# New layout for the one-hot tiles of the MoE row-list build, with the index over choice and tile innermost and pre-expanded comparison tables

A Trainium2 kernel in raw Bass, reviewed for correctness before it was run.

## The reference

~~~python
import numpy as np
import jax
import jax.numpy as jnp
def _softmax(x, axis=-1):
    return jax.nn.softmax(x, axis=axis)
def _gelu(x):
    return jax.nn.gelu(x, approximate=True)
def _silu(x):
    return jax.nn.silu(x)
def _sigmoid(x):
    return jax.nn.sigmoid(x)
def _layernorm(x, axis=-1, eps=1e-05):
    m = jnp.mean(x, axis=axis, keepdims=True)
    v = jnp.var(x, axis=axis, keepdims=True)
    return (x - m) / jnp.sqrt(v + eps)
def _scatter_add(tgt, idx, src, axis=0):
    return tgt.at[idx].add(src)
def _segment_sum(src, seg, n):
    return jax.ops.segment_sum(src, seg, n)
kernel_name = 'mk_macaron_d2_jaxref_r8_f5cf4f'
def setup_inputs(seed: int=0):
    np.random.seed(seed)
    _w = jnp.asarray
    def _L0_attn_setup():
        import jax, jax.numpy as jnp
        import numpy as np
        B, S, E = (4, 256, 128)
        H, KVH = (16, 4)
        D = E // H
        QL, KVL = (64, 32)
        ROPE_BASE = 10000.0
        def _rope(x):
            d = x.shape[-1]
            inv_freq = 1.0 / ROPE_BASE ** (jnp.arange(0, d, 2, dtype=jnp.float32) / d)
            t = jnp.arange(x.shape[1], dtype=jnp.float32)
            freqs = jnp.outer(t, inv_freq)
            cos = jnp.cos(freqs)[None, :, None, :].astype(x.dtype)
            sin = jnp.sin(freqs)[None, :, None, :].astype(x.dtype)
            x1, x2 = (x[..., ::2], x[..., 1::2])
            r1 = x1 * cos - x2 * sin
            r2 = x1 * sin + x2 * cos
            return jnp.stack([r1, r2], axis=-1).reshape(x.shape)
        key = jax.random.key(seed)
        ks = jax.random.split(key, 7)
        s = 0.02
        return {'x': jax.random.normal(ks[0], (B, S, E), dtype=jnp.float32), 'Wqa': jax.random.normal(ks[1], (E, QL), dtype=jnp.float32) * s, 'Wqb': jax.random.normal(ks[2], (QL, E), dtype=jnp.float32) * s, 'Wkva': jax.random.normal(ks[3], (E, KVL), dtype=jnp.float32) * s, 'Wkvb': jax.random.normal(ks[4], (KVL, KVH * D * 2), dtype=jnp.float32) * s, 'Wout': jax.random.normal(ks[5], (E, E), dtype=jnp.float32) * s, 'bout': jax.random.normal(ks[6], (E,), dtype=jnp.float32) * s}
    _L0_attn_in = _L0_attn_setup()
    def _L0_ffn_setup():
        import jax, jax.numpy as jnp
        import numpy as np
        BLOCK = 16
        _GRID = jnp.array([0.0, 0.5, 1.0, 1.5, 2.0, 3.0, 4.0, 6.0], dtype=jnp.float32)
        _MID = jnp.array([0.25, 0.75, 1.25, 1.75, 2.5, 3.5, 5.0], dtype=jnp.float32)
        def fp4_quant_dequant(x):
            shape = x.shape
            xb = x.reshape(shape[:-1] + (shape[-1] // BLOCK, BLOCK))
            scale = jnp.max(jnp.abs(xb), axis=-1, keepdims=True) / 6.0
            scale = jnp.maximum(scale, jnp.float32(1e-12))
            xn = xb / scale
            idx = jnp.searchsorted(_MID, jnp.abs(xn))
            q = _GRID[idx] * jnp.sign(xn) * scale
            return q.reshape(shape)
        def fp4_linear(x, w):
            xq = fp4_quant_dequant(x)
            wq = fp4_quant_dequant(w)
            return jnp.einsum('bsk,nk->bsn', xq, wq)
        key = jax.random.key(seed)
        k1, k2, k3, k4 = jax.random.split(key, 4)
        H, I = (128, 352)
        x = jax.random.normal(k1, (4, 512, H), dtype=jnp.float32)
        w_gate = jax.random.normal(k2, (I, H), dtype=jnp.float32) * 0.02
        w_up = jax.random.normal(k3, (I, H), dtype=jnp.float32) * 0.02
        w_down = jax.random.normal(k4, (H, I), dtype=jnp.float32) * 0.02
        return {'x': x, 'w_gate': w_gate, 'w_up': w_up, 'w_down': w_down}
    _L0_ffn_in = _L0_ffn_setup()
    def _L1_attn_setup():
        import jax, jax.numpy as jnp
        import numpy as np
        D_MODEL = 128
        NHEAD = 16
        WIN = 128
        key = jax.random.key(seed)
        k0, k1, k2 = jax.random.split(key, 3)
        B, S = (4, 512)
        x = jax.random.normal(k0, (B, S, D_MODEL), dtype=jnp.float32)
        Wqkv = jax.random.normal(k1, (D_MODEL, 3 * D_MODEL), dtype=jnp.float32) * 0.02
        bqkv = jnp.zeros((3 * D_MODEL,), dtype=jnp.float32)
        Wout = jax.random.normal(k2, (D_MODEL, D_MODEL), dtype=jnp.float32) * 0.02
        bout = jnp.zeros((D_MODEL,), dtype=jnp.float32)
        return {'x': x, 'Wqkv': Wqkv, 'bqkv': bqkv, 'Wout': Wout, 'bout': bout}
    _L1_attn_in = _L1_attn_setup()
    def _L1_ffn_setup():
        import jax, jax.numpy as jnp
        import numpy as np
        D_MODEL = 128
        D_FF = 512
        N_EXPERTS = 8
        TOP_K = 2
        B, T = (4, 256)
        key = jax.random.key(seed)
        ks = jax.random.split(key, 5)
        x = jax.random.normal(ks[0], (B, T, D_MODEL), dtype=jnp.float32)
        def lin(k, shape, fan_in):
            return jax.random.normal(k, shape, dtype=jnp.float32) / np.float32(np.sqrt(fan_in))
        return {'x': x, 'router_w': lin(ks[1], (N_EXPERTS, D_MODEL), D_MODEL), 'w_gate': lin(ks[2], (N_EXPERTS, D_MODEL, D_FF), D_MODEL), 'w_up': lin(ks[3], (N_EXPERTS, D_MODEL, D_FF), D_MODEL), 'w_down': lin(ks[4], (N_EXPERTS, D_FF, D_MODEL), D_FF)}
    _L1_ffn_in = _L1_ffn_setup()
    _d = {'L0_attn_x': _L0_attn_in['x'], 'L0_attn_Wqa': _L0_attn_in['Wqa'], 'L0_attn_Wqb': _L0_attn_in['Wqb'], 'L0_attn_Wkva': _L0_attn_in['Wkva'], 'L0_attn_Wkvb': _L0_attn_in['Wkvb'], 'L0_attn_Wout': _L0_attn_in['Wout'], 'L0_attn_bout': _L0_attn_in['bout'], 'L0_ffn_w_gate': _L0_ffn_in['w_gate'], 'L0_ffn_w_up': _L0_ffn_in['w_up'], 'L0_ffn_w_down': _L0_ffn_in['w_down'], 'L1_attn_Wqkv': _L1_attn_in['Wqkv'], 'L1_attn_bqkv': _L1_attn_in['bqkv'], 'L1_attn_Wout': _L1_attn_in['Wout'], 'L1_attn_bout': _L1_attn_in['bout'], 'L1_ffn_router_w': _L1_ffn_in['router_w'], 'L1_ffn_w_gate': _L1_ffn_in['w_gate'], 'L1_ffn_w_up': _L1_ffn_in['w_up'], 'L1_ffn_w_down': _L1_ffn_in['w_down']}
    _x0 = _d['L0_attn_x']
    _d['L0_attn_x'] = jax.random.normal(jax.random.fold_in(jax.random.key(seed), 1), (16, 256, 128), dtype=_x0.dtype)
    del _x0
    return _d
def reference(L0_attn_x, L0_attn_Wqa, L0_attn_Wqb, L0_attn_Wkva, L0_attn_Wkvb, L0_attn_Wout, L0_attn_bout, L0_ffn_w_gate, L0_ffn_w_up, L0_ffn_w_down, L1_attn_Wqkv, L1_attn_bqkv, L1_attn_Wout, L1_attn_bout, L1_ffn_router_w, L1_ffn_w_gate, L1_ffn_w_up, L1_ffn_w_down):
    def _L0_attn_ref(x, Wqa, Wqb, Wkva, Wkvb, Wout, bout):
        import jax, jax.numpy as jnp
        import numpy as np
        B, S, E = (4, 256, 128)
        H, KVH = (16, 4)
        D = E // H
        QL, KVL = (64, 32)
        ROPE_BASE = 10000.0
        def _rope(x):
            d = x.shape[-1]
            inv_freq = 1.0 / ROPE_BASE ** (jnp.arange(0, d, 2, dtype=jnp.float32) / d)
            t = jnp.arange(x.shape[1], dtype=jnp.float32)
            freqs = jnp.outer(t, inv_freq)
            cos = jnp.cos(freqs)[None, :, None, :].astype(x.dtype)
            sin = jnp.sin(freqs)[None, :, None, :].astype(x.dtype)
            x1, x2 = (x[..., ::2], x[..., 1::2])
            r1 = x1 * cos - x2 * sin
            r2 = x1 * sin + x2 * cos
            return jnp.stack([r1, r2], axis=-1).reshape(x.shape)
        b, s, _ = x.shape
        scale = D ** (-0.5)
        q = (x @ Wqa @ Wqb).reshape(b, s, H, D)
        kv = (x @ Wkva @ Wkvb).reshape(b, s, KVH, D, 2)
        k, v = (kv[..., 0], kv[..., 1])
        q = _rope(q)
        k = _rope(k)
        g = H // KVH
        k = jnp.repeat(k, g, axis=2)
        v = jnp.repeat(v, g, axis=2)
        scores = jnp.einsum('bqhd,bkhd->bhqk', q, k) * scale
        causal = jnp.triu(jnp.ones((s, s), dtype=bool), k=1)
        scores = jnp.where(causal[None, None], -jnp.inf, scores)
        w = jax.nn.softmax(scores, axis=-1)
        out = jnp.einsum('bhqk,bkhd->bqhd', w, v).reshape(b, s, E)
        return out @ Wout + bout
    def _L0_ffn_ref(x, w_gate, w_up, w_down):
        import jax, jax.numpy as jnp
        import numpy as np
        BLOCK = 16
        _GRID = jnp.array([0.0, 0.5, 1.0, 1.5, 2.0, 3.0, 4.0, 6.0], dtype=jnp.float32)
        _MID = jnp.array([0.25, 0.75, 1.25, 1.75, 2.5, 3.5, 5.0], dtype=jnp.float32)
        def fp4_quant_dequant(x):
            shape = x.shape
            xb = x.reshape(shape[:-1] + (shape[-1] // BLOCK, BLOCK))
            scale = jnp.max(jnp.abs(xb), axis=-1, keepdims=True) / 6.0
            scale = jnp.maximum(scale, jnp.float32(1e-12))
            xn = xb / scale
            idx = jnp.searchsorted(_MID, jnp.abs(xn))
            q = _GRID[idx] * jnp.sign(xn) * scale
            return q.reshape(shape)
        def fp4_linear(x, w):
            xq = fp4_quant_dequant(x)
            wq = fp4_quant_dequant(w)
            return jnp.einsum('bsk,nk->bsn', xq, wq)
        gate = fp4_linear(x, w_gate)
        y = fp4_linear(x, w_up)
        h = jax.nn.silu(gate) * y
        return fp4_linear(h, w_down)
    def _L1_attn_ref(x, Wqkv, bqkv, Wout, bout):
        import jax, jax.numpy as jnp
        import numpy as np
        D_MODEL = 128
        NHEAD = 16
        WIN = 128
        B, S, dm = x.shape
        H, W = (NHEAD, WIN)
        Dh = dm // H
        nb = S // W
        qkv = (x @ Wqkv + bqkv).reshape(B, S, 3, H, Dh)
        q = qkv[:, :, 0].transpose(0, 2, 1, 3)
        k = qkv[:, :, 1].transpose(0, 2, 1, 3)
        v = qkv[:, :, 2].transpose(0, 2, 1, 3)
        qb = q.reshape(B, H, nb, W, Dh)
        kb = k.reshape(B, H, nb, W, Dh)
        vb = v.reshape(B, H, nb, W, Dh)
        kp = jnp.pad(kb, ((0, 0), (0, 0), (1, 1), (0, 0), (0, 0)))
        vp = jnp.pad(vb, ((0, 0), (0, 0), (1, 1), (0, 0), (0, 0)))
        kwin = jnp.concatenate([kp[:, :, :-2], kp[:, :, 1:-1], kp[:, :, 2:]], axis=3)
        vwin = jnp.concatenate([vp[:, :, :-2], vp[:, :, 1:-1], vp[:, :, 2:]], axis=3)
        scale = jnp.float32(1.0 / np.sqrt(dm))
        scores = jnp.einsum('bhnqd,bhnkd->bhnqk', qb, kwin) * scale
        n = jnp.arange(nb)[:, None, None]
        i = jnp.arange(W)[None, :, None]
        j = jnp.arange(3 * W)[None, None, :]
        qpos = n * W + i
        kpos = n * W - W + j
        mask = (jnp.abs(kpos - qpos) <= W) & (kpos >= 0) & (kpos < S)
        scores = jnp.where(mask[None, None], scores, jnp.float32(-1e+30))
        attn = jax.nn.softmax(scores, axis=-1)
        out = jnp.einsum('bhnqk,bhnkd->bhnqd', attn, vwin)
        out = out.reshape(B, H, S, Dh).transpose(0, 2, 1, 3).reshape(B, S, dm)
        return out @ Wout + bout
    def _L1_ffn_ref(x, router_w, w_gate, w_up, w_down):
        import jax, jax.numpy as jnp
        import numpy as np
        D_MODEL = 128
        D_FF = 512
        N_EXPERTS = 8
        TOP_K = 2
        B, T = (4, 256)
        Bx, Tx, D = x.shape
        xf = x.reshape(-1, D)
        logits = xf @ router_w.T
        scores = jax.nn.softmax(logits, axis=-1)
        topk_scores, topk_ids = jax.lax.top_k(scores, TOP_K)
        topk_scores = topk_scores / topk_scores.sum(-1, keepdims=True)
        cw = (jax.nn.one_hot(topk_ids, N_EXPERTS, dtype=xf.dtype) * topk_scores[..., None]).sum(1)
        def body(acc, inputs):
            wg, wu, wd, w = inputs
            h = jax.nn.silu(xf @ wg) * (xf @ wu)
            acc = acc + w[:, None] * (h @ wd)
            return (acc, None)
        out, _ = jax.lax.scan(body, jnp.zeros_like(xf), (w_gate, w_up, w_down, cw.T))
        return out.reshape(Bx, Tx, D)
    x = L0_attn_x
    x = x + 0.5 * _L0_ffn_ref(_layernorm(x, axis=-1), L0_ffn_w_gate, L0_ffn_w_up, L0_ffn_w_down)
    x = x + _L0_attn_ref(_layernorm(x, axis=-1), L0_attn_Wqa, L0_attn_Wqb, L0_attn_Wkva, L0_attn_Wkvb, L0_attn_Wout, L0_attn_bout)
    x = x + 0.5 * _L0_ffn_ref(_layernorm(x, axis=-1), L0_ffn_w_gate, L0_ffn_w_up, L0_ffn_w_down)
    x = x + 0.5 * _L1_ffn_ref(_layernorm(x, axis=-1), L1_ffn_router_w, L1_ffn_w_gate, L1_ffn_w_up, L1_ffn_w_down)
    x = x + _L1_attn_ref(_layernorm(x, axis=-1), L1_attn_Wqkv, L1_attn_bqkv, L1_attn_Wout, L1_attn_bout)
    x = x + 0.5 * _L1_ffn_ref(_layernorm(x, axis=-1), L1_ffn_router_w, L1_ffn_w_gate, L1_ffn_w_up, L1_ffn_w_down)
    return x
_drawn_inputs = setup_inputs
def setup_inputs(seed=0):
    import zlib
    import numpy as np
    out = dict(_drawn_inputs(seed))
    spreads = {'L1_attn_bqkv': (0.0, 0.617), 'L1_attn_bout': (0.0, 0.1)}
    factors = {'L0_attn_Wqa': 8.0,
     'L0_attn_Wqb': 8.0,
     'L0_attn_Wkva': 8.0,
     'L0_attn_Wkvb': 8.0,
     'L0_attn_Wout': 8.0,
     'L1_attn_Wqkv': 5.836,
     'L0_attn_bout': 3.635,
     'L0_ffn_w_gate': 3.505,
     'L0_ffn_w_up': 3.429,
     'L0_ffn_w_down': 3.329}
    for name, (base, spread) in spreads.items():
        noise = np.random.default_rng([zlib.crc32(name.encode()), seed]).standard_normal(out[name].shape)
        drawn = base * np.exp(spread * noise) if base else spread * noise
        out[name] = jnp.asarray(drawn.astype(out[name].dtype))
    for name, factor in factors.items():
        out[name] = (out[name] * factor).astype(out[name].dtype)
    return out
~~~

## The kernel before

This version passed the check below.

Parts that the change does not touch are left out, as marked.

~~~python
from contextlib import ExitStack
import numpy as np
import concourse.bass as bass
from concourse import mybir
F32 = mybir.dt.float32
BF16 = mybir.dt.bfloat16
I32 = mybir.dt.int32
ALU = mybir.AluOpType
ACT = mybir.ActivationFunctionType
AX = mybir.AxisListType
P = 128
D = 128
B, S = 16, 256
NT = B * S // P
EPS = 1e-5
I0 = 352
BLK = 16
NBX, NBH = D // BLK, I0 // BLK
HC = [(0, 128), (128, 128), (256, 96)]
EXPO, HALF = 0x7F800000, 0x00400000
BINADE, BASE = 2.0 ** 23 / 12, 2.0 ** 23 * 2 / 3
MAGIC = 1.5 * 2.0 ** 22
NUDGE = 1.0 - 2.0 ** -22
H, DH = 16, 8
SL = 64
QL, KVL = 64, 32
NEG = -1e30
NE, FF = 8, 512
FC = FF // P
GT = 4
NG = NT // GT
RING = 4
NS = 72
UN = 24
TABLES = P + 2 * P + 3 * 384
NL = NS + RING
assert NS % UN == 0 and UN % RING == 0 and NS >= (2 * NT * P + NE * (P - 1)) // P
CR = 2
ROUND = 1.5 * 2.0 ** 23
def ds(start, n):
    return slice(start, start + n) if isinstance(start, int) else bass.ds(start, n)
class Chain:
    def __init__(self, eng, sem):
        self.eng, self.sem, self.base, self.n = eng, sem, 0, 0
    def did(self, ins):
        ins.then_inc(self.sem, 1)
        self.n += 1
    def settle(self):
        self.wait_ge(self.sem, self.base + self.n)
    def wait_ge(self, sem, value):
# ... lines 51 to 57 left out
    def leave(self, passes):
        assert self.n == self.per_pass, (self.n, self.per_pass)
        self.base, self.n = self.start + passes * self.per_pass, 0
def quantise(nc, ch, src, t, cols, free=None, read=None):
    c = slice(*cols)
    b = slice(cols[0] // BLK, cols[1] // BLK)
# ... lines 64 to 92 left out
QD = 6
def dequantise(nc, out, t, cols, minus, done):
# ... lines 95 to 97 left out
    q = t["mg"][:, c]
    nc.gpsimd.tensor_tensor(q, t["xn"][:, c], t["mg"][:, c], ALU.subtract).then_inc(minus[0], 1)
    nc.gpsimd.wait_ge(*minus)
    nc.gpsimd.tensor_tensor(out[:, c].rearrange("p (n k) -> p n k", k=BLK), q.rearrange("p (n k) -> p n k", k=BLK),
                            t["scale"][:, b].unsqueeze(2).broadcast_to([P, nb, BLK]), ALU.mult).then_inc(done, 1)
class Stats:
    def __init__(self, k):
# ... lines 105 to 107 left out
        self.ready = k.sem("statistics_ready")
    def vector(self, eng, ch, phase):
        k, v = self.k, self.k.nc.vector
        me, ve, mo, vo = (k.bn[:, :, c] for c in (1, 2, 4, 5))
# ... lines 112 to 125 left out
    def scalar(self, eng, phase):
        k = self.k
        eng.wait_ge(self.var, phase + 1)
        k.nc.scalar.activation(k.std[:, :], k.veps[:, :], ACT.Sqrt).then_inc(self.std, 1)
def bn_stats(k, tile):
    return k.nc.vector.bn_stats(k.bn[:, ds(tile, 1), :], k.X[:, ds(tile, 1), :])
def normalise(k, tile, out):
    return k.nc.vector.tensor_scalar(out, k.X[:, ds(tile, 1), :], k.mean[:, ds(tile, 1)],
                                     k.rstd[:, ds(tile, 1)], ALU.subtract, ALU.mult)
class Ffn:
    N = NT // 2
    STEPS, FIRST = N + 5, 4
    HID = 2 * D
# ... lines 139 to 159 left out
    def later(self, i, n=1):
        return self.run or not isinstance(i, int) or i >= n
    def walk(self, eng, fn, ch=None, per=0):
        for z in range(self.FIRST):
            fn(z, z % 2)
# ... lines 165 to 172 left out
        for z in range(self.FIRST + 2 * passes, self.STEPS):
            fn(z, z % 2)
    def vector(self, eng, ch):
        k, v = self.k, self.k.nc.vector
        x0, q0, HID = self.x0, self.q0, self.HID
# ... lines 178 to 200 left out
        def fn(z, p):
# ... lines 202 to 205 left out
            if self.has(z) or self.has(z - 2):
# ... lines 207 to 209 left out
                ch.run(v.scalar_tensor_tensor(xn, mg, BASE, xn, ALU.add, ALU.add))
                v.scalar_tensor_tensor(mg, mg, BASE, xn, ALU.add, ALU.subtract).then_inc(self.s_rounded, 1)
            if self.has(z - 1):
                eng.wait_ge(self.s_silu, x0 + z)
# ... lines 214 to 216 left out
    def add(self, eng, i):
        k, v = self.k, self.k.nc.vector
        eng.wait_ge(self.s_y_ps, self.x0 + i + 1)
        v.scalar_tensor_tensor(k.X[:, ds(2 * i, 2), :], k.PS[:, 7, 0:256].rearrange("p (a b) -> p a b", a=2),
                               0.5, k.X[:, ds(2 * i, 2), :], ALU.mult, ALU.add).then_inc(self.s_added, 1)
        eng.wait_ge(self.s_added, self.x0 + i + 1)
        for j in range(2):
# ... lines 224 to 285 left out
    def scalar(self, eng):
# ... lines 287 to 306 left out
        def fn(z, p):
            if self.has(z):
                eng.wait_ge(self.s_xqT_ps, x0 + z + 1)
                if self.later(z):
                    eng.wait_ge(self.s_gu_ps, x0 + z)
                s.activation(k.xqT[:, :], k.PS[:, 4, 0:256], ACT.Copy).then_inc(self.s_xqT, 1)
                if not isinstance(z, int) or z + 2 < self.N:
                    eng.wait_ge(self.s_xn_read, q0 + z + 1)
# ... lines 315 to 321 left out
            if self.has(z - 2):
# ... lines 323 to 325 left out
                s.activation(k.hqT[:, :, 0:2, :].rearrange("p a b c -> p a (b c)"), k.PS[:, 5:7, 0:256], ACT.Copy)
                s.activation(k.hqT[0:96, :, 2, :], k.PS[0:96, 5:7, 256:384], ACT.Copy).then_inc(self.s_hqT, 1)
        self.walk(eng, fn)
class Attention:
# ... lines 330 to 374 left out
    LOW_ORDER = [(2, "split", 1), (5, "s", 7), (3, "nat", 2), (5, "pv", 2), (3, "nat", 3), (3, "nat", 4),
# ... lines 376 to 380 left out
    FULL_ORDER = [(5, "back"), (5, "norm"), (4, "s", 2), (3, "nat", 6), (3, "nat", 7), (4, "s", 3), (5, "oT"),
# ... lines 382 to 386 left out
    BUFFERED = ("xT", "proj", "s", "nat", "back")
    SMALL = ("low", "mT", "oT", "y")
    STEPS, FIRST, PASSES = B + 5, 7, 3
# ... lines 390 to 394 left out
    def users(self, t, names):
        for stage, name, *arg in self.ORDER:
            if name in names and (name != "low" or self.low):
                if not isinstance(t, int) or 0 <= t - stage - self.b0 < B:
                    yield name, arg[0] if arg else 0, t - stage
    def walk(self, eng, fn, ch=None, per=0):
        turn = 0
        def step(t, phase):
# ... lines 403 to 457 left out
    def tensor(self, eng):
        k, t = self.k, self.k.nc.tensor
        KP = self.KP
# ... lines 461 to 558 left out
    def scalar(self, eng):
        k, s = self.k, self.k.nc.scalar
        def fn(name, a, b, p):
            if name == "xT":
                eng.wait_ge(self.s_xnT_ps, b + 1)
                if self.later(b):
                    eng.wait_ge(self.s_low_ps if self.low else self.s_proj_ps, b)
                s.activation(k.xnT[:, :], k.PS[:, self.bank, 0:S], ACT.Copy).then_inc(self.s_xnT, 1)
            elif name == "low" and self.low:
                eng.wait_ge(self.s_low_ps, b + 1)
                if self.later(b):
                    eng.wait_ge(self.s_proj_ps, b)
                s.activation(k.low[:, :], k.PS[0:QL + KVL, 1, 0:S], ACT.Copy).then_inc(self.s_low, 1)
            elif name == "proj":
                eng.wait_ge(self.s_proj_ps, b + 1)
# ... lines 574 to 577 left out
                s.activation(k.r0[:, :, 0:self.W], k.PS[:, self.bank:self.bank + 2, 0:self.W],
                             ACT.Copy).then_inc(self.s_r, 1)
            elif name == "mT":
                eng.wait_ge(self.s_mT_ps, b + 1)
                if self.later(b, self.b0 + 1):
                    eng.wait_ge(self.s_mput, 64 * (b - self.b0))
                s.activation(k.mrow[:, :], k.PS[0:32, 1, 0:P].bitcast(BF16), ACT.Copy).then_inc(self.s_mrow, 1)
            elif name == "s":
                eng.wait_ge(self.s_s_ps, 8 * b + a + 1)
# ... lines 587 to 591 left out
            elif name == "evac":
# ... lines 593 to 595 left out
                s.activation(k.heads[:, 2 * a:2 * a + 2, :], k.PS[:, 0, :].rearrange("p (g t) -> p g t", g=2),
                             ACT.Copy).then_inc(self.s_heads, 1)
            elif name == "oT":
                eng.wait_ge(self.s_oT_ps, b + 1)
                if self.later(b):
                    eng.wait_ge(self.s_y_ps, b)
                s.activation(k.oT[:, :], k.PS[:, 1, 0:S], ACT.Copy).then_inc(self.s_oT, 1)
        self.walk(eng, fn)
    def vector(self, eng, ch):
        k, v = self.k, self.k.nc.vector
        low, n = self.low, H + self.KH
# ... lines 607 to 611 left out
        def fn(name, a, b, p):
# ... lines 613 to 646 left out
            elif name == "split":
                ch.run(v.tensor_copy(qs[:, :, 3:6:2, :], dq.unsqueeze(2).broadcast_to([P, 2 * H, 2, DH])))
                v.tensor_tensor(qs[:, :, 4, :], dq, qs[:, :, 3, :], ALU.subtract).then_inc(self.s_split_q, 1)
            elif name == "nat":
                if a == 0 and self.later(b):
# ... lines 652 to 661 left out
            elif name == "max":
# ... lines 663 to 671 left out
                v.scalar_tensor_tensor(mh[:, :, 1, :], m, -1.0, mh[:, :, 0, :], ALU.mult,
                                       ALU.subtract).then_inc(self.s_m, 1)
            elif name == "norm":
                eng.wait_ge(self.s_back_ps, b + 1)
# ... lines 676 to 679 left out
                v.tensor_tensor(k.o[:, :, :].rearrange("p a (h c) -> p (a h) c", c=DH), o[:, :, 0:DH],
                                k.den[:, :].unsqueeze(2).broadcast_to([P, 2 * H, DH]), ALU.mult).then_inc(self.s_o, 1)
            elif name == "add":
                eng.wait_ge(self.s_y_ps, b + 1)
# ... lines 684 to 689 left out
    def gpsimd(self, eng, ch):
        k, g = self.k, self.k.nc.gpsimd
        KH, GV = self.KH, self.GV
# ... lines 693 to 704 left out
        def fn(name, a, b, p):
            if name == "split" and a == 0:
# ... lines 707 to 718 left out
                ch.settle()
                g.tensor_tensor(ks[:, :, :, 1, :], dk, ks[:, :, :, 0, :], ALU.subtract).then_inc(self.s_split_k, 1)
            elif name == "stk" and a == 0:
                eng.wait_ge(self.s_r, b + 1)
# ... lines 723 to 754 left out
class Moe:
    def __init__(self, k, name, run, last):
# ... lines 757 to 786 left out
        self.ld0, self.st0 = run * 16 * (NS // RING + 1), run * 16 * (NS // RING)
        self.ga0 = run * 16 * (NG // RING)
        self.s_ld = [k.sem(f"moe_loaded_{i}") for i in range(RING)]
        self.s_st = [k.sem(f"moe_stored_{i}") for i in range(RING)]
        self.s_ga = [k.sem(f"moe_gathered_{i}") for i in range(RING)]
    def tensor(self, eng):
# ... lines 793 to 804 left out
            last.then_inc(self.s_lgT_ps, 1)
        def back(r):
            eng.wait_ge(self.s_lgT, r + 1)
            for j in range(GT):
                last = t.transpose(k.PS[:, 4 + 3 * r, j * P:(j + 1) * P], k.lgT[:, r, j * P:(j + 1) * P], k.ident[:, :])
            last.then_inc(self.s_lg_ps, 1)
        for g in range(5):
            transposes(g)
        logits(0)
        for g in range(5, NG):
            transposes(g)
        back(0)
        logits(1)
        back(1)
        eng.wait_ge(self.s_mask, 1)
        t.matmul(k.PS[:, 5, 0:NT * NE], k.before[:, :], k.chosen[:, :], start=True, stop=True)
        t.matmul(k.PS[:, 6, 0:NT * NE], k.onesb[:, :], k.chosen[:, :], start=True, stop=True).then_inc(self.s_rank_ps, 1)
        for g in range(NG):
            eng.wait_ge(self.s_hot, g + 1)
            eng.wait_ge(self.s_part, g + 1)
            for i in range(2 * GT):
                last = t.matmul(k.PS[:, 7, 0:2 * NL], k.hotb[:, g % 2, i, :], k.hota[:, g % 2, i, :],
                                start=g + i == 0, stop=g == NG - 1 and i == 2 * GT - 1, skip_group_check=True)
            last.then_inc(self.s_list_ps, 1)
        eng.sem_inc(self.s_y_ps, CR)
        eng.wait_ge(self.s_eid, 1)
        def expert(n):
            return t.value_load(k.eid[0:1, ds(n, 1)], min_val=0, max_val=NE - 1)
        def xT(n, r, before, back):
            eng.wait_ge(self.s_ld[r], self.ld0 + 16 * before + 16)
            if back:
                eng.wait_ge(self.s_xT, n - 1)
            t.transpose(k.PS[:, 7 * (r % 2), 0:P], k.xs[:, r, 0:D], k.ident[:, :]).then_inc(self.s_xT_ps, 1)
        def up(n, p, w):
            if w == 0:
                eng.wait_ge(self.s_xT, n + 1)
                eng.wait_ge(self.s_wst, n + 1)
                eng.wait_ge(self.s_silu, n - 1 + CR)
            else:
                eng.wait_ge(self.s_h, n - 1 + CR)
            for c in range(FC):
                last = t.matmul(k.PS[:, 1 + 2 * p + w, c * P:(c + 1) * P],
                                k.wst[:, 1 - p, w, c * P:(c + 1) * P], k.xTs[:, p, :],
# ... lines 848 to 853 left out
        with eng.Fori(0, NS // UN) as m:
            e = expert(UN * m)
            for u in range(UN):
# ... lines 857 to 859 left out
                xT(i + 2, (u + 2) % RING, UN // RING * m + (u + 2) // RING, True)
                e1 = expert(i + 1) if u + 1 < UN else None
                eng.wait_ge(self.s_h, i + 1 + CR)
                eng.wait_ge(self.s_y, i + CR)
                for c in range(FC):
                    last = t.matmul(k.PS[:, 6, 0:D], k.hs[:, p, c * P:(c + 1) * P], k.wdn[:, ds(e, 1), c, :].squeeze(1),
                                    start=c == 0, stop=c == FC - 1)
                last.then_inc(self.s_y_ps, 1)
                e = e1
    def scalar(self, eng):
        k, s = self.k, self.k.nc.scalar
        for g in range(NG):
            eng.wait_ge(self.s_xnT_ps, g + 1)
            if g >= 4:
                eng.wait_ge(self.s_lgT_ps, 1)
            s.activation(k.xnTg[g % 4], k.PS[:, g % 4, :], ACT.Copy).then_inc(self.s_xnT, 1)
            if g % 4 == 3:
                eng.wait_ge(self.s_lgT_ps, g // 4 + 1)
                s.activation(k.lgT[:, g // 4, :], k.PS[:, 5 + g // 4, :], ACT.Copy).then_inc(self.s_lgT, 1)
        eng.wait_ge(self.s_lg, 1)
        s.activation(k.ex[:, :, :], k.lg[:, :, :], ACT.Exp).then_inc(self.s_e, 1)
        for g in range(NG):
            eng.wait_ge(self.s_eq, g + 1)
            if g >= 2:
                eng.wait_ge(self.s_list_ps, g - 1)
            for r in range(2):
                rows = slice(r * GT, r * GT + GT)
                last = s.activation(k.hota[:, g % 2, rows, NL:2 * NL], k.eqa[:, g % 2, rows, :], ACT.Copy,
                                    scale=k.lists[:, P + NL + r:P + NL + r + 1])
            last.then_inc(self.s_part, 1)
        eng.sem_inc(self.s_silu, CR)
        def weights(n, p, back):
            e = s.value_load(k.eid[0:1, ds(n, 1)], min_val=0, max_val=NE - 1)
            if back:
                eng.wait_ge(self.s_up_ps, n - 1)
            s.activation(k.wst[:, 1 - p, :, :], k.wgu[:, :, ds(e, 1), :].squeeze(2), ACT.Copy).then_inc(self.s_wst, 1)
        def xT(n, p, back):
            eng.wait_ge(self.s_xT_ps, n + 1)
            if back:
                eng.wait_ge(self.s_up_ps, n - 1)
            s.activation(k.xTs[:, p, :], k.PS[:, 7 * p, 0:P], ACT.Copy).then_inc(self.s_xT, 1)
        def silu(n, p):
            eng.wait_ge(self.s_gate_ps, n + 1)
            eng.wait_ge(self.s_h, n - 1 + CR)
            s.activation(k.sgs[:, p, :], k.PS[:, 1 + 2 * p, :], ACT.Silu).then_inc(self.s_silu, 1)
        eng.wait_ge(self.s_eid, 1)
        weights(0, 0, False)
        eng.wait_ge(self.s_list_ps, NG)
        weights(1, 1, False)
        xT(0, 0, False)
        xT(1, 1, False)
        silu(0, 0)
        with eng.Fori(0, NS // RING) as m:
            for u in range(RING):
                i, p = RING * m + u, u % 2
                weights(i + 2, p, True)
                silu(i + 1, 1 - p)
                xT(i + 2, p, True)
        for g in range(NG):
            eng.wait_ge(self.s_ga[g % RING], self.ga0 + 16 * (g // RING) + 16)
            for j in range(GT):
                for r in range(2):
                    y, t = k.yr[:, g % RING, j, r, :], g * GT + j
                    last = s.activation(y, y, ACT.Copy, scale=k.wt[:, r, t:t + 1])
            last.then_inc(self.s_scaled, 1)
    def vector(self, eng, ch):
        k, v = self.k, self.k.nc.vector
        for s, n in ((self.s_h, CR), (self.s_y, CR)):
            eng.sem_inc(s, n)
        for g in range(NG):
            for j in range(GT):
                last = normalise(k, g * GT + j, k.xng[g][:, j, :])
            last.then_inc(self.s_xn, 1)
        ends = self.route(eng, ch)
        def hot(g, u):
            if not isinstance(g, int):
                eng.wait_ge(self.s_list_ps, g - 1)
            at, n = ds(g * GT, GT), [P, 2, GT, NL]
            hotb, eqa, tiles = (x[:, u, :, :].rearrange("p (r j) c -> p r j c", r=2) for x in (k.hotb, k.eqa, k.hota))
            iota = k.iotab[:, :].unsqueeze(1).unsqueeze(1)
            tile = k.iotab[:, ds(g * GT + 2, GT)].unsqueeze(1).unsqueeze(3).broadcast_to(n)
            v.tensor_tensor(eqa, iota[:, :, :, 0:NL].broadcast_to(n), k.qab[:, :, at].unsqueeze(3).broadcast_to(n),
                            ALU.is_equal).then_inc(self.s_eq, 1)
            v.tensor_tensor(hotb, iota.broadcast_to([P, 2, GT, P]),
                            k.qb[:, :, at].unsqueeze(3).broadcast_to([P, 2, GT, P]), ALU.is_equal)
            eng.wait_ge(self.s_eq, g + 1)
            v.tensor_tensor(tiles[:, :, :, 0:NL], eqa, tile, ALU.mult).then_inc(self.s_hot, 1)
        hot(0, 0)
        hot(1, 1)
        with eng.Fori(1, NG // 2) as m:
            for u in range(2):
                hot(2 * m + u, u)
        self.experts(eng, ch, ends)
        eng.wait_ge(self.s_list_ps, NG)
        ch.run(v.tensor_copy(k.low_part[:, :], k.PS[:, 7, NL:2 * NL]))
        ch.run(v.scalar_tensor_tensor(k.row[:, :], k.PS[:, 7, 0:NL], 2.0 * P, k.low_part[:, :], ALU.mult, ALU.add))
        ch.run(v.tensor_tensor(k.dst[:, :], k.row[:, :], k.lists[:, P:P + NL], ALU.max))
        v.tensor_scalar(k.src[:, :], k.dst[:, :], 1, None, ALU.logical_shift_right).then_inc(self.s_list, 1)
        def h(n, p):
            eng.wait_ge(self.s_silu, n + 1 + CR)
            eng.wait_ge(self.s_up_ps, n + 1)
            eng.wait_ge(self.s_y_ps, n - 1 + CR)
            v.tensor_tensor(k.hs[:, p, :], k.sgs[:, p, :], k.PS[:, 2 + 2 * p, :], ALU.mult).then_inc(self.s_h, 1)
        def tiles(m):
            for u in range(RING):
                i, p = RING * m + u, u % 2
                h(i + 1, 1 - p)
                eng.wait_ge(self.s_y_ps, i + 1 + CR)
# ... lines 968 to 970 left out
        h(0, 0)
        tiles(0)
        with eng.Fori(1, NS // RING) as m:
            tiles(m)
        for g in range(NG):
            eng.wait_ge(self.s_scaled, g + 1)
            tiles = k.X[:, g * GT:(g + 1) * GT, :]
            for r, sem in ((0, self.s_half), (1, self.s_added)):
                v.tensor_tensor(tiles, tiles, k.yr[:, g % RING, :, r, :], ALU.add).then_inc(sem, 1)
                eng.wait_ge(sem, g + 1)
            if not self.last:
                for j in range(GT):
                    bn_stats(k, g * GT + j)
    def route(self, eng, ch):
        k, v = self.k, self.k.nc.vector
        lg, ex, oh, kk = k.lg[:, :, :], k.ex[:, :, :], k.oh, k.key[:, :, :]
        def bc(x):
            return x.unsqueeze(2).broadcast_to([P, NT, NE])
        for r in range(2):
            half = slice(r * NT // 2, (r + 1) * NT // 2)
# ... lines 991 to 1000 left out
        for r in range(2):
            ch.run(v.tensor_reduce(k.top[:, r, :], src, AX.X, ALU.max))
            ch.run(v.tensor_tensor(kk, src, bc(k.top[:, r, :]), ALU.is_lt))
            ch.run(v.scalar_tensor_tensor(kk, kk, float(NE), iota, ALU.mult, ALU.add))
            ch.run(v.tensor_reduce(k.mx[:, :], kk, AX.X, ALU.min))
            ch.run(v.tensor_tensor(oh[:, r, :, :], iota, bc(k.mx[:, :]), ALU.is_equal))
            if r == 0:
                ch.run(v.scalar_tensor_tensor(k.ex2[:, :, :], oh[:, 0, :, :], -2.0, ex, ALU.mult, ALU.add))
                src = k.ex2[:, :, :]
        chosen = k.chosen[:, :].rearrange("p (t e) -> p t e", e=NE)
        v.tensor_tensor(chosen, oh[:, 0, :, :], oh[:, 1, :, :], ALU.add).then_inc(self.s_mask, 1)
        ch.run(v.tensor_tensor(k.mx[:, :], k.top[:, 0, :], k.top[:, 1, :], ALU.add))
        ch.run(v.reciprocal(k.mx[:, :], k.mx[:, :]))
        ch.run(v.tensor_scalar(k.mx[:, :], k.mx[:, :], 0.5, None, ALU.mult))
        for r in range(2):
            ch.did(v.tensor_tensor(k.wt[:, r, :], k.top[:, r, :], k.mx[:, :], ALU.mult))
        eng.wait_ge(self.s_rank_ps, 1)
        a, b = k.ex, k.ex2
        tot = k.lg[:, :, :]
        ch.did(v.tensor_copy(tot, k.PS[:, 6, 0:NT * NE].rearrange("p (t e) -> p t e", e=NE)))
        ch.run(v.tensor_copy(a[:, :, :], k.PS[:, 6, 0:NT * NE].rearrange("p (t e) -> p t e", e=NE)))
        d = 1
        while d < NT:
            ch.did(v.tensor_copy(b[:, 0:d, :], a[:, 0:d, :]))
            ch.run(v.tensor_tensor(b[:, d:, :], a[:, d:, :], a[:, 0:NT - d, :], ALU.add))
            a, b, d = b, a, 2 * d
        nt, e0, e1 = k.small[:, 0, :], k.small[:, 1, :], k.small[:, 2, :]
        ch.run(v.tensor_scalar(nt, a[:, NT - 1, :], P - 1.0, 1.0 / P, ALU.add, ALU.mult))
        ch.run(v.tensor_scalar(nt, nt, -(0.5 - 1.0 / 256), ROUND, ALU.add, ALU.add))
        ch.run(v.tensor_scalar(nt, nt, ROUND, None, ALU.subtract))
        ch.run(v.tensor_copy(e0, nt))
        for d in (1, 2, 4):
            ch.did(v.tensor_copy(e1[:, 0:d], e0[:, 0:d]))
            ch.run(v.tensor_tensor(e1[:, d:], e0[:, d:], e0[:, 0:NE - d], ALU.add))
            e0, e1 = e1, e0
        ch.run(v.tensor_tensor(e1, e0, nt, ALU.subtract))
        ch.run(v.tensor_scalar(e1, e1, float(P), None, ALU.mult))
        s = a[:, :, :]
        ch.run(v.tensor_tensor(s, s, tot, ALU.subtract))
        ch.run(v.tensor_tensor(s, s, k.PS[:, 5, 0:NT * NE].rearrange("p (t e) -> p t e", e=NE), ALU.add))
        ch.run(v.tensor_tensor(s, s, e1.unsqueeze(1).broadcast_to([P, NT, NE]), ALU.add))
        for r in range(2):
            ch.run(v.tensor_tensor(kk, s, oh[:, r, :, :], ALU.mult))
            ch.run(v.tensor_reduce(k.top[:, r, :], kk, AX.X, ALU.add))
        ch.run(v.tensor_scalar(k.qa[:, :, :], k.top[:, :, :], 1.0 / P, -(0.5 - 1.0 / 256), ALU.mult, ALU.add))
        ch.run(v.tensor_scalar(k.qa[:, :, :], k.qa[:, :, :], ROUND, None, ALU.add))
        ch.did(v.tensor_scalar(k.qab[:, :, :], k.qa[:, :, :], ROUND, None, ALU.subtract))
        ch.run(v.tensor_scalar(k.qa[:, :, :], k.qa[:, :, :], ROUND, None, ALU.subtract))
        ch.run(v.scalar_tensor_tensor(k.qb[:, :, :], k.qa[:, :, :], -1.0 * P, k.top[:, :, :], ALU.mult, ALU.add))
        return e0
    def experts(self, eng, ch, e0):
        k, v = self.k, self.k.nc.vector
        ends = e0[0:1, :].unsqueeze(1).broadcast_to([1, NS + 2, NE])
        tile = k.tiles[0:1, :].unsqueeze(2).broadcast_to([1, NS + 2, NE])
        ch.run(v.tensor_tensor(k.cmp[0:1, :, :], tile, ends, ALU.is_ge))
        ch.run(v.tensor_reduce(k.eidf[0:1, :], k.cmp[0:1, :, :], AX.X, ALU.add))
        v.tensor_scalar(k.eid[0:1, :], k.eidf[0:1, :], NE - 1.0, None, ALU.min).then_inc(self.s_eid, 1)
    def gpsimd(self, eng, ch):
        k, g = self.k, self.k.nc.gpsimd
        for u in range(RING):
            if self.run:
                eng.wait_ge(self.s_ld[u], self.ld0)
        eng.wait_ge(k.sem("pad_rows_stored"), 32)
        eng.wait_ge(self.s_stored, 16 * NG)
        eng.wait_ge(self.s_list, 1)
        def gather(i):
            g.indirect_dma_start(k.xs[:, i % RING, :], None, k.rows[:, :],
                                 bass.IndirectOffsetOnAxis(ap=k.src[:, i:i + 1], axis=0)).then_inc(self.s_ld[i % RING], 16)
        for i in range(RING):
            gather(i)
        for i in range(NS):
# ... lines 1072 to 1075 left out
            g.indirect_dma_start(k.outs, bass.IndirectOffsetOnAxis(ap=k.dst[:, i:i + 1], axis=0),
                                 k.ys[:, u, :], None).then_inc(self.s_st[u], 16)
    def sync(self, sp, out):
        k = self.k
        for g in range(NG):
            sp.wait_ge(self.s_xn, g + 1)
            sp.dma_start(k.rows[2 * P + g * GT * P:2 * P + (g + 1) * GT * P, :].rearrange("(j p) d -> p j d", p=P),
                         k.xng[g]).then_inc(self.s_stored, 16)
        for u in range(RING):
# ... lines 1085 to 1087 left out
        def put(g):
            if self.last:
                sp.dma_start(out[g * GT * P:(g + 1) * GT * P, :].rearrange("(t p) d -> p t d", p=P),
                             k.X[:, g * GT:(g + 1) * GT, :]).then_inc(k.sem("stored"), 16)
        for g in range(NG):
            u = g % RING
            if g >= RING:
# ... lines 1095 to 1105 left out
class Core:
    def __init__(self, nc, ctx):
        self.nc, self.ctx, self.sems = nc, ctx, {}
        def sb(name, shape, dt=F32):
            return ctx.enter_context(nc.sbuf_tensor(name, shape, dt))
# ... lines 1111 to 1153 left out
        stage = self.pt[:, :, :, :].rearrange("p a b c -> p (a b c)")
        self.tload, self.bload = stage[:, 0:TABLES], stage[:, TABLES:TABLES + 5 * D]
        self.bpart = stage[:, TABLES + 5 * D:TABLES + 10 * D].bitcast(BF16)[:, 0:5 * D]
        self.heads_ = self.wraw[:, 0:1024]
        self.heads = self.heads_.rearrange("p (g t) -> p g t", g=4)
        self.o, self.oT = sb("o", [P, 2, D]), sb("oT", [P, S])
        self.rw, self.wgu = sb("rw", [P, 32]), sb("wgu", [P, 2, NE, FF])
        self.wdn = sb("wdn", [P, NE, FC, D])
        wide = [x[:, :, :].rearrange("p g t -> p (g t)").bitcast(F32) for x in self.qT + self.kT[0:2]]
        self.xng = [wide[g // 2][:, (g % 2) * GT * D:(g % 2 + 1) * GT * D].rearrange("p (j d) -> p j d", d=D)
                    for g in range(NG)]
        self.xnTg = [wide[4][:, 0:GT * P], wide[4][:, GT * P:2 * GT * P],
                     self.heads_[:, 0:GT * P], self.heads_[:, GT * P:2 * GT * P]]
        self.lg, self.ex, self.ex2 = (sb(n, [P, NT, NE]) for n in ("lg", "ex", "ex2"))
        self.key, self.oh = sb("key", [P, NT, NE]), sb("oh", [P, 2, NT, NE])
        self.chosen, self.before = sb("chosen", [P, NT * NE], BF16), sb("before", [P, P], BF16)
        self.onesb = sb("onesb", [P, P], BF16)
        self.mx, self.top, self.wt = sb("mx", [P, NT]), sb("top", [P, 2, NT]), sb("wt", [P, 2, NT])
        self.iota, self.tiles = sb("iota", [P, NE]), sb("tiles", [1, NS + 2])
        self.small, self.cmp = sb("small", [P, 3, NE]), sb("cmp", [1, NS + 2, NE])
        self.eidf, self.eid = sb("eidf", [1, NS + 2]), sb("eid", [1, NS + 2], I32)
        self.lists, self.iotab = sb("lists", [P, P + NL + 2]), sb("iotab", [P, P], BF16)
        self.qa, self.qab, self.qb = sb("qa", [P, 2, NT]), sb("qab", [P, 2, NT], BF16), sb("qb", [P, 2, NT], BF16)
        self.low_part, self.row = sb("low_part", [P, NL]), sb("row", [P, NL])
        self.dst, self.src = sb("dst", [P, NL], I32), sb("src", [P, NL], I32)
        hot = self.pt[:, 0:3].rearrange("p a b c -> p (a b c)").bitcast(BF16)
        self.hotb = hot[:, 0:2 * 2 * GT * P].rearrange("p (u i c) -> p u i c", u=2, c=P)
        self.hota = hot[:, 2 * 2 * GT * P:2 * 2 * GT * (P + 2 * NL)].rearrange("p (u i c) -> p u i c", u=2, c=2 * NL)
        self.eqa = hot[:, 2 * 2 * GT * (P + 2 * NL):2 * 2 * GT * (P + 3 * NL)].rearrange("p (u i c) -> p u i c", u=2, c=NL)
        self.lgT = self.pt[:, 3, :, :]
        self.xs, self.ys = sb("xs", [P, RING, D]), sb("ys", [P, RING, D])
        self.yr = self.pt[:, :, :, :].rearrange("p u a (b r d) -> p u (a b) r d", r=2, d=D)
        self.xTs = sb("xTs", [P, 2, P])
        self.sgs, self.hs, self.wst = self.pt[:, 0, :, :], self.pt[:, 1, :, :], self.pt[:, 2:4, :, :]
        self.rows = nc.dram_tensor("rows", ((2 + NT) * P, D), F32, kind="Internal").ap()
        self.outs = nc.dram_tensor("outs", ((2 * NT + RING) * P, D), F32, kind="Internal").ap()
        self.PS = ctx.enter_context(nc.psum_tensor("PS", [P, 8, 512], F32))
    def sem(self, name):
        if name not in self.sems:
            self.sems[name] = self.ctx.enter_context(self.nc.semaphore(name))
        return self.sems[name]
NPH = 6
def build(nc, a, out):
    with ExitStack() as ctx:
        k = Core(nc, ctx)
        s_pad = k.sem("pad_rows_stored")
        s_x, s_w, s_out = k.sem("x_loaded"), k.sem("weights_loaded"), k.sem("stored")
        s_wz, s_wq, s_wTp, s_wT = k.sem("w_zeroed"), k.sem("w_quantised"), k.sem("w_transposed"), k.sem("w_copied")
        s_w2, s_wr, s_wm = k.sem("later_weights_loaded"), k.sem("w_rounded"), k.sem("w_minus")
        s_vec, s_pool, s_masks = k.sem("vector_chain"), k.sem("pool_chain"), k.sem("masks_ready")
# ... lines 1204 to 1209 left out
        ENGINES = 4
        NLOAD = 24
# ... lines 1212 to 1216 left out
        def _(sp):
# ... lines 1218 to 1256 left out
            for i in range(2):
                sp.dma_start(k.rows[i * P:(i + 1) * P, :], k.ident[:, :]).then_inc(s_pad, 16)
            sp.wait_ge(s_w2, 16 * NW_LOADS)
            for ph in kinds:
# ... lines 1261 to 1264 left out
            sp.wait_ge(s_phase, ENGINES * NPH)
            sp.wait_ge(s_out, 16 * NG)
        @block.gpsimd
        def _(pool):
# ... lines 1269 to 1273 left out
            for x in stacks + [k.vt[:, :, :, :]]:
                ch.did(nc.gpsimd.memset(x, 0.0))
            ch.did(nc.gpsimd.memset(k.gone[:, :], 1.0))
            ch.settle()
            for j in range(2):
                ch.did(nc.gpsimd.memset(k.ks[:, j, :].rearrange("p (h s d) -> p h s d", s=8, d=DH)[:, :, 6, 0:2], 1.0))
            ch.run(nc.gpsimd.memset(k.vt[:, :, :, DH:DH + 1], 1.0))
            pool.wait_ge(s_wr, 1)
            dequantise(nc, k.wq, k.qt, (0, k.NW), (s_wm, 1), s_wq)
            for i, ph in enumerate(kinds):
                ph.gpsimd(pool, ch)
                ended(pool, i)
        @block.vector
        def _(dve):
            ch = Chain(dve, s_vec)
            dve.wait_ge(s_x, 16)
            with dve.Fori(0, NT // 8) as m:
                for j in range(8):
                    bn_stats(k, 8 * m + j)
            dve.wait_ge(s_w, 16 * NW_FIRST)
            quantise(nc, ch, k.wraw, k.qt, (0, k.NW)).then_inc(s_wr, 1)
            ch.did(nc.vector.tensor_copy(k.identb[:, :], k.ident[:, :]))
            ch.did(nc.vector.tensor_scalar(k.before[:, :], k.tload[:, 0:P], 0.0, None, ALU.is_lt))
            ch.did(nc.vector.memset(k.onesb[:, :], 1.0))
            nc.vector.tensor_copy(k.tables[:, :], k.tload[:, P:]).then_inc(s_masks, 1)
            dve.wait_ge(s_wTp, 1)
            for w in range(2):
                for c, (o, m) in enumerate(HC):
                    ch.did(nc.vector.tensor_copy(k.wguT[:, w, o:o + m], k.PS[:, w, c * P:c * P + m]))
            for c, (o, m) in enumerate(HC):
                last = nc.vector.tensor_copy(k.wdT[0:m, c, :], k.PS[0:m, 2, c * P:(c + 1) * P])
            last.then_inc(s_wT, 1)
            for i, ph in enumerate(kinds):
                if i == 1:
                    dve.wait_ge(s_w2, 16 * NW_LOADS)
                    ch.did(nc.vector.tensor_copy(k.iotab[:, :], k.lists[:, 0:P]))
                    split_bias(nc.vector, ch, k).then_inc(s_bias, 1)
                stats.vector(dve, ch, i)
                ph.vector(dve, ch)
                ended(dve, i)
        @block.scalar
        def _(act):
            for i, ph in enumerate(kinds):
                stats.scalar(act, i)
                ph.scalar(act)
                ended(act, i)
        @block.tensor
        def _(pe):
            pe.wait_ge(s_w, 16 * NW_FIRST)
            pe.wait_ge(s_wq, 1)
            for w in range(2):
                for c in range(3):
                    nc.tensor.transpose(k.PS[:, w, c * P:(c + 1) * P], k.wq[:, (3 * w + c) * P:(3 * w + c + 1) * P],
                                        k.ident[:, :])
            for c, (o, m) in enumerate(HC):
                last = nc.tensor.transpose(k.PS[0:m, 2, c * P:(c + 1) * P], k.wq[:, 6 * P + o:6 * P + o + m], k.ident[:, :])
            last.then_inc(s_wTp, 1)
# ... lines 1331 to 1338 left out
NW_FIRST = 6 + 1 + 2
NW_LOADS = 7 + 9 + 2 + 6 + NE
_SHAPE = (B, S, D)
def kernel(**inputs):
# ... lines 1343 to 1364 left out
    arrays["iota"] = _np.tile(_np.arange(NE, dtype=f), (P, 1))
    p, c = _np.arange(P)[:, None], _np.arange(NL)[None, :]
    arrays["lists"] = _np.concatenate([_np.tile(_np.arange(P), (P, 1)), P * (c % RING) + p, 2 * p, 2 * p + 1], 1).astype(f)
# ... lines 1368 to 1373 left out
    args = {n: nc.dram_tensor(f"in_{n}", x.shape, _mybir.dt.from_np(x.dtype), kind="ExternalInput").ap()
            for n, x in arrays.items()}
    out = nc.dram_tensor("out_0", (B * S, D), _mybir.dt.float32, kind="ExternalOutput").ap()
# ... lines 1377 to 1380 left out
~~~

## The change

The list build of each MoE phase makes one-hot matrices in bf16 with three VectorE `tensor_tensor` operations per group of four tiles. The change moves the index over choice and tile to the innermost position of `hotb`, `hota` and `eqa`, and keeps `qab`, `qb`, the iota and the tile numbers in matching layouts. Every operand then runs with unit step along its last dimension, so the operations can use VectorE's two-per-cycle 16-bit mode instead of broadcasting a single value along the row. The matmuls pick up one column set per index through a strided access.

~~~diff
--- before.py
+++ after.py
@@ -822,9 +822,9 @@
         for g in range(NG):
             eng.wait_ge(self.s_hot, g + 1)
             eng.wait_ge(self.s_part, g + 1)
             for i in range(2 * GT):
-                last = t.matmul(k.PS[:, 7, 0:2 * NL], k.hotb[:, g % 2, i, :], k.hota[:, g % 2, i, :],
+                last = t.matmul(k.PS[:, 7, 0:2 * NL], k.hotb[:, g % 2, :, i], k.hota[:, g % 2, :, i],
                                 start=g + i == 0, stop=g == NG - 1 and i == 2 * GT - 1, skip_group_check=True)
             last.then_inc(self.s_list_ps, 1)
         eng.sem_inc(self.s_y_ps, CR)
         eng.wait_ge(self.s_eid, 1)
@@ -883,9 +883,9 @@
             if g >= 2:
                 eng.wait_ge(self.s_list_ps, g - 1)
             for r in range(2):
                 rows = slice(r * GT, r * GT + GT)
-                last = s.activation(k.hota[:, g % 2, rows, NL:2 * NL], k.eqa[:, g % 2, rows, :], ACT.Copy,
+                last = s.activation(k.hota[:, g % 2, NL:2 * NL, rows], k.eqa[:, g % 2, :, rows], ACT.Copy,
                                     scale=k.lists[:, P + NL + r:P + NL + r + 1])
             last.then_inc(self.s_part, 1)
         eng.sem_inc(self.s_silu, CR)
         def weights(n, p, back):
@@ -933,18 +933,14 @@
         ends = self.route(eng, ch)
         def hot(g, u):
             if not isinstance(g, int):
                 eng.wait_ge(self.s_list_ps, g - 1)
-            at, n = ds(g * GT, GT), [P, 2, GT, NL]
-            hotb, eqa, tiles = (x[:, u, :, :].rearrange("p (r j) c -> p r j c", r=2) for x in (k.hotb, k.eqa, k.hota))
-            iota = k.iotab[:, :].unsqueeze(1).unsqueeze(1)
-            tile = k.iotab[:, ds(g * GT + 2, GT)].unsqueeze(1).unsqueeze(3).broadcast_to(n)
-            v.tensor_tensor(eqa, iota[:, :, :, 0:NL].broadcast_to(n), k.qab[:, :, at].unsqueeze(3).broadcast_to(n),
-                            ALU.is_equal).then_inc(self.s_eq, 1)
-            v.tensor_tensor(hotb, iota.broadcast_to([P, 2, GT, P]),
-                            k.qb[:, :, at].unsqueeze(3).broadcast_to([P, 2, GT, P]), ALU.is_equal)
+            hotb, eqa, tiles = k.hotb[:, u], k.eqa[:, u], k.hota[:, u, 0:NL]
+            qa, qb, tile = (x[:, ds(g, 1), :] for x in (k.qab, k.qb, k.tileb))
+            v.tensor_tensor(eqa, k.iota8[:, 0:NL, :], qa.broadcast_to([P, NL, 2 * GT]), ALU.is_equal).then_inc(self.s_eq, 1)
+            v.tensor_tensor(hotb, k.iota8[:, :, :], qb.broadcast_to([P, P, 2 * GT]), ALU.is_equal)
             eng.wait_ge(self.s_eq, g + 1)
-            v.tensor_tensor(tiles[:, :, :, 0:NL], eqa, tile, ALU.mult).then_inc(self.s_hot, 1)
+            v.tensor_tensor(tiles, eqa, tile.broadcast_to([P, NL, 2 * GT]), ALU.mult).then_inc(self.s_hot, 1)
         hot(0, 0)
         hot(1, 1)
         with eng.Fori(1, NG // 2) as m:
             for u in range(2):
@@ -1043,11 +1039,16 @@
             ch.run(v.tensor_tensor(kk, s, oh[:, r, :, :], ALU.mult))
             ch.run(v.tensor_reduce(k.top[:, r, :], kk, AX.X, ALU.add))
         ch.run(v.tensor_scalar(k.qa[:, :, :], k.top[:, :, :], 1.0 / P, -(0.5 - 1.0 / 256), ALU.mult, ALU.add))
         ch.run(v.tensor_scalar(k.qa[:, :, :], k.qa[:, :, :], ROUND, None, ALU.add))
-        ch.did(v.tensor_scalar(k.qab[:, :, :], k.qa[:, :, :], ROUND, None, ALU.subtract))
+        by_tile = lambda x, r: x[:, r, :].rearrange("p (g j) -> p g j", g=NG)
+        for r in range(2):
+            ch.did(v.tensor_scalar(k.qab[:, :, r * GT:(r + 1) * GT], by_tile(k.qa, r), ROUND, None, ALU.subtract))
         ch.run(v.tensor_scalar(k.qa[:, :, :], k.qa[:, :, :], ROUND, None, ALU.subtract))
-        ch.run(v.scalar_tensor_tensor(k.qb[:, :, :], k.qa[:, :, :], -1.0 * P, k.top[:, :, :], ALU.mult, ALU.add))
+        for r in range(2):
+            ch.did(v.scalar_tensor_tensor(k.qb[:, :, r * GT:(r + 1) * GT], by_tile(k.qa, r), -1.0 * P, by_tile(k.top, r),
+                                          ALU.mult, ALU.add))
+        ch.settle()
         return e0
     def experts(self, eng, ch, e0):
         k, v = self.k, self.k.nc.vector
         ends = e0[0:1, :].unsqueeze(1).broadcast_to([1, NS + 2, NE])
@@ -1171,16 +1172,17 @@
         self.mx, self.top, self.wt = sb("mx", [P, NT]), sb("top", [P, 2, NT]), sb("wt", [P, 2, NT])
         self.iota, self.tiles = sb("iota", [P, NE]), sb("tiles", [1, NS + 2])
         self.small, self.cmp = sb("small", [P, 3, NE]), sb("cmp", [1, NS + 2, NE])
         self.eidf, self.eid = sb("eidf", [1, NS + 2]), sb("eid", [1, NS + 2], I32)
-        self.lists, self.iotab = sb("lists", [P, P + NL + 2]), sb("iotab", [P, P], BF16)
-        self.qa, self.qab, self.qb = sb("qa", [P, 2, NT]), sb("qab", [P, 2, NT], BF16), sb("qb", [P, 2, NT], BF16)
+        self.lists, self.iota8 = sb("lists", [P, P + NL + 2]), sb("iota8", [P, P, 2 * GT], BF16)
+        self.tileb = sb("tileb", [P, NG, 2 * GT], BF16)
+        self.qa, self.qab, self.qb = sb("qa", [P, 2, NT]), sb("qab", [P, NG, 2 * GT], BF16), sb("qb", [P, NG, 2 * GT], BF16)
         self.low_part, self.row = sb("low_part", [P, NL]), sb("row", [P, NL])
         self.dst, self.src = sb("dst", [P, NL], I32), sb("src", [P, NL], I32)
         hot = self.pt[:, 0:3].rearrange("p a b c -> p (a b c)").bitcast(BF16)
-        self.hotb = hot[:, 0:2 * 2 * GT * P].rearrange("p (u i c) -> p u i c", u=2, c=P)
-        self.hota = hot[:, 2 * 2 * GT * P:2 * 2 * GT * (P + 2 * NL)].rearrange("p (u i c) -> p u i c", u=2, c=2 * NL)
-        self.eqa = hot[:, 2 * 2 * GT * (P + 2 * NL):2 * 2 * GT * (P + 3 * NL)].rearrange("p (u i c) -> p u i c", u=2, c=NL)
+        self.hotb = hot[:, 0:2 * 2 * GT * P].rearrange("p (u c i) -> p u c i", u=2, c=P)
+        self.hota = hot[:, 2 * 2 * GT * P:2 * 2 * GT * (P + 2 * NL)].rearrange("p (u c i) -> p u c i", u=2, c=2 * NL)
+        self.eqa = hot[:, 2 * 2 * GT * (P + 2 * NL):2 * 2 * GT * (P + 3 * NL)].rearrange("p (u c i) -> p u c i", u=2, c=NL)
         self.lgT = self.pt[:, 3, :, :]
         self.xs, self.ys = sb("xs", [P, RING, D]), sb("ys", [P, RING, D])
         self.yr = self.pt[:, :, :, :].rearrange("p u a (b r d) -> p u (a b) r d", r=2, d=D)
         self.xTs = sb("xTs", [P, 2, P])
@@ -1305,9 +1307,12 @@
             last.then_inc(s_wT, 1)
             for i, ph in enumerate(kinds):
                 if i == 1:
                     dve.wait_ge(s_w2, 16 * NW_LOADS)
-                    ch.did(nc.vector.tensor_copy(k.iotab[:, :], k.lists[:, 0:P]))
+                    ch.did(nc.vector.tensor_copy(k.iota8[:, :, :], k.lists[:, 0:P].unsqueeze(2).broadcast_to([P, P, 2 * GT])))
+                    for r in range(2):
+                        ch.did(nc.vector.tensor_copy(k.tileb[:, :, r * GT:(r + 1) * GT],
+                                                     k.lists[:, 2:2 + NT].rearrange("p (g j) -> p g j", g=NG)))
                     split_bias(nc.vector, ch, k).then_inc(s_bias, 1)
                 stats.vector(dve, ch, i)
                 ph.vector(dve, ch)
                 ended(dve, i)
~~~

## The check

The check is the build for the chip, then a run in the instruction-level simulator with its race detector on. The run must end, and the outputs must be finite and agree with the reference within bounds. The ways it can end:

A. it passes
B. a data race: two accesses to the same memory (SBUF, PSUM or DRAM) that nothing orders, a PSUM bank conflict among them
C. a semaphore race: a wait that different increments can meet, or an increment or clear that is not ordered with a wait and can change what the wait sees
D. deadlock or hang: instructions wait on each other for ever, whether the build finds the cycle, the simulator stops, or the run times out
E. NaN or inf turns up in an output or on the way
F. wrong values: finite, but they differ from the reference by more than the check allows
G. a read of memory that was never written or still holds another tile's data, or an access out of bounds
H. the build refuses the kernel: no space, an operand or instruction that the hardware rules do not allow, or a check of the builder such as low-precision accumulation
I. the chip stops the program with an error

## The review, before the run

**Sizes of the views.** NT = 32, NG = 8, GT = 4, NL = 76.
- `hotb` takes 2048 bf16 elements = 2·128·8.
- `hota` takes 2048..4480, which is 2432 = 2·152·8.
- `eqa` takes 4480..5696, which is 1216 = 2·76·8.
- `pt[:, 0:3]` appears to hold 6144 bf16, since its quarter serves as a [2, 512] fp32 tile.

`u` stays outermost, so the two buffers keep the byte ranges they had. The aliases with `sgs`, `hs`, `wst` and `yr` therefore keep their old ordering.

**Index agreement.** The inner index must mean r·GT + j everywhere.
- `qab` and `qb` are written at `r * GT:(r + 1) * GT` from `by_tile(x, r)`, which is [P, 8, 4] on both sides.
- `tileb[:, g, r*4+j]` gets `lists[:, 2 + 4g + j]`. The old `iotab[:, ds(g * GT + 2, GT)]` gave the same 2 + 4g + j.
- ScalarE uses `rows = slice(r * GT, r * GT + GT)` on both `hota` and `eqa`, with the matching scale 2p + r.
- The matmul takes `[:, g % 2, :, i]` from both operands: lhsT [128, 128] and rhs [128, 152]. This is the same sum over i as before.

**Coverage.** `hota` 0:NL is written by the product and NL:2·NL by the two activations. Both halves of `qab`, `qb` and `tileb` are written, and `iota8` is written whole. No element is read unwritten.

**Order inside `hot`.**
- The `eqa` operation raises `s_eq`. ScalarE and the later product both wait on it.
- The product raises `s_hot` after `hotb` in the same in-order queue, as before.
- TensorE waits on `s_hot` and `s_part`.
- Reuse for g ≥ 2 waits on `s_list_ps, g - 1`, meaning the matmuls of g−2 are done. Those waited for ScalarE's part of g−2. This covers `hotb`, `hota` and `eqa`.
- The loop `Fori(1, NG // 2)` gives g = 2..7, so `ds(g, 1)` stays inside NG = 8. `s_eq` and `s_hot` still rise once per group, to 8.
- The regions of `hota` written by VectorE and ScalarE are now disjoint contiguous halves, where before they interleaved.

**Order in `route`.** Two `did` writes of `qab` read `qa`, then the in-place subtract on `qa` follows on the same engine. This is the write-after-read the old code had, and `ch.run` then settles. The two `qb` writes read settled `qa` and `top`, and `ch.settle()` closes them before `hot` reads them.

**Tables.** `iota8` and `tileb` are filled after the `s_w2` wait, so `lists` is loaded. Their `did` counts are settled during phase 1 or 2, long before the first MoE phase. The three increments, where there was one, fall outside any counted loop, so the `per_pass` assertion is not affected.

**Operand rules.** A stationary step of 8 elements lies inside the range the Trainium skill page "TensorE: Matmul & The Clock Gate" gives for fast weight load. bf16 starts at any even byte satisfy the alignment rule on the "SBUF — State Buffer" page. An integer on the last dimension is already used in `k.bn[:, :, c]`. Broadcasting a size-1 sliced dimension to NL gives step 0 in the middle dimension. All VectorE patterns have at most two free dimensions, and all start at partition 0.

**Numerics.** Values are integers up to 255 (2p + 1), tile numbers up to 33 and slots up to 127. All are exact in bf16, and each PSUM sum is exact in fp32.

**Least trusted place.** SBUF space deserves the least trust. `iota8` is 128·8·2 = 2048 bytes per partition against 256 for `iotab`, and `tileb` adds 128, so the net growth is about 1.9 KiB. The heavy reuse of `pt`, `wraw` and `qT` shows that space was once tight. The visible large tensors (`wgu` 32 KiB, and `X`, `wdn` and `pt` at 16 KiB each) plus a guess for the rest come to about 195 KiB of about 208 KiB. A remaining use of `iotab` in the omitted lines would also stop the build, but every visible use was replaced.

Chances: A 0.86, B 0.03, C 0.01, D 0.01, E 0.01, F 0.02, G 0.01, H 0.05, I 0.00.

Forecast: A

## The result

The version failed with a data race.

~~~text
RaceCondition: Single-core race (core 0)
WRITE(qa) without proper synchronization with prior op READ(qa) which is DVE instruction #1079, but this WRITE is only synchronized with DVE instructions through #1078.
Prior Instruction I-4606 : DVE TensorScalarPtr wait:S[vector_chain]>=525 out=[dt.bfloat16@qab_set:[[64, 128], [8, 8], [1, 4]]] in=[dt.float32@qa_set:[[64, 128], [1, 32]], 12582912] op0=AluOpType.subtract reverse0=False op1=AluOpType.bypass reverse1=False apply_transpose=False is_tensor_scalar_addr=False is_scalar_tensor_tensor=False is_tensor_tensor_scan=False negate_second_output=False  update:S[vector_chain]++1
Current Instruction I-4608 : DVE TensorScalarPtr out=[dt.float32@qa_set:[[64, 128], [1, 64]]] in=[dt.float32@qa_set:[[64, 128], [1, 64]], 12582912] op0=AluOpType.subtract reverse0=False op1=AluOpType.bypass reverse1=False apply_transpose=False is_tensor_scalar_addr=False is_scalar_tensor_tensor=False is_tensor_tensor_scan=False negate_second_output=False  update:S[vector_chain]++1
~~~

## The repair

A later version passed the same check. Against the failing version:

~~~diff
--- before.py
+++ after.py
@@ -1037,18 +1037,19 @@
         ch.run(v.tensor_tensor(s, s, e1.unsqueeze(1).broadcast_to([P, NT, NE]), ALU.add))
         for r in range(2):
             ch.run(v.tensor_tensor(kk, s, oh[:, r, :, :], ALU.mult))
             ch.run(v.tensor_reduce(k.top[:, r, :], kk, AX.X, ALU.add))
         ch.run(v.tensor_scalar(k.qa[:, :, :], k.top[:, :, :], 1.0 / P, -(0.5 - 1.0 / 256), ALU.mult, ALU.add))
         ch.run(v.tensor_scalar(k.qa[:, :, :], k.qa[:, :, :], ROUND, None, ALU.add))
         by_tile = lambda x, r: x[:, r, :].rearrange("p (g j) -> p g j", g=NG)
         for r in range(2):
             ch.did(v.tensor_scalar(k.qab[:, :, r * GT:(r + 1) * GT], by_tile(k.qa, r), ROUND, None, ALU.subtract))
+        ch.settle()
         ch.run(v.tensor_scalar(k.qa[:, :, :], k.qa[:, :, :], ROUND, None, ALU.subtract))
         for r in range(2):
             ch.did(v.scalar_tensor_tensor(k.qb[:, :, r * GT:(r + 1) * GT], by_tile(k.qa, r), -1.0 * P, by_tile(k.top, r),
                                           ALU.mult, ALU.add))
         ch.settle()
         return e0
     def experts(self, eng, ch, e0):
         k, v = self.k, self.k.nc.vector
         ends = e0[0:1, :].unsqueeze(1).broadcast_to([1, NS + 2, NE])
~~~

## Why

The fault is in `route`, where the rounded quotient of the slot by `P` is written to `qab` and then, in place, to `qa`:

- `for r in range(2):` with `ch.did(v.tensor_scalar(k.qab[:, :, r * GT:(r + 1) * GT], by_tile(k.qa, r), ROUND, None, ALU.subtract))` reads the two halves of `qa`, 32 columns each.
- `ch.run(v.tensor_scalar(k.qa[:, :, :], k.qa[:, :, :], ROUND, None, ALU.subtract))` then overwrites all 64 columns in place.

`did` only raises the semaphore and counts it: `ins.then_inc(self.sem, 1)` and `self.n += 1`. It waits for nothing. The body of `run` is left out. The printed write carries no wait while the instruction after an earlier `run` does, so `run` evidently settles after its instruction, not before it.

The printed instructions fit this.

- I-4606 has a bf16 `qab` output of [8, 8], [1, 4] and a `qa` input of [1, 32]. It is a half read.
- It carries `wait:S[vector_chain]>=525`, the settle of the preceding `run`, so by position it is the trip r = 0. That wait covers DVE work up to the instruction before it, which the tool calls #1078.
- One instruction number lies between I-4606 and I-4608, which fits the trip r = 1.
- I-4608 writes [1, 64] of `qa` with no wait. The engine's last wait is still the one for 525, so the write is "only synchronized with DVE instructions through #1078", while the read is #1079.

This is a write-after-read race on one engine. The value that was missing is 525 + 2 = 527.

The version before had the same kind of pair: one `did` reading the whole of `qa`, directly followed by the in-place write, also without a settle between. It passed. Two things changed: the read became two half reads, so extents no longer match the write's, and the first read is no longer the instruction directly in front of the write. The runs do not settle which of these took away the acceptance. They also do not show whether the checker would object to the r = 1 read by itself; only the first pair is reported.

The repair adds `ch.settle()` after the `qab` loop. `settle` is `self.wait_ge(self.sem, self.base + self.n)`, and the two `did` calls have raised the count by two. The in-place write now waits until both half reads have finished. This is a real ordering edge and cures the race; it does not merely quiet the message. It is the repair's only changed line.

The new layout of `hotb`, `hota` and `eqa`, the tables `iota8` and `tileb`, the matmul slices and the two-part `qb` write play no part. The `qb` reads come after a settled `run`, and the closing `ch.settle()` orders the `qb` writes before their readers. The repaired version kept all of these and passed.

## On a chip

Nothing shown establishes harm on a chip. The Trainium skill's page "VectorE: DVE Perf Modes" measures wrong data from a missing wait only for a read after a write on one engine, and says that an instruction that is not held may start before the earlier one has drained; it gives no result for a write after a read. If the write did overtake a read, `qab` would take values with `ROUND` subtracted twice.

## The review in hindsight

The step that went wrong is: "This is the write-after-read the old code had, and `ch.run` then settles." It found the right pair of accesses and then closed the question by analogy. It assumed that the acceptance of the old pair would carry over, but the old pair was one full-width read directly followed by the write. The new code has two half reads, and the first is no longer adjacent to the write.

The second half of the sentence also offers a settle that comes too late. A settle after the in-place write protects later readers of `qa`; it orders nothing between the reads and that write.

The visible text was enough to doubt it. `did` contains only `then_inc` and a count, and no `settle` stands between the loop and the in-place write. The same patch does put `ch.settle()` after the `qb` loop, there for the readers of `qb`; the `qab` loop has none before the overwrite that follows it. The review gave B 0.03 and spent its greatest doubt on SBUF space, which was not where the version failed.

## What to carry to other kernels

When one instruction is split into several, redo the hazards of its neighbours: a write that followed one matching read without a wait may be refused once that read has become two partial ones. For each overwrite, find the wait that stands before it and check that its value counts every earlier read of those bytes that nothing else orders, on the same engine too. A settle after the write does not order the reads before it. A passing earlier version is at most evidence for the exact pair of accesses that it contained.
